# Cross-partition maxima of b0 and Ws0 moved from GpSimd to a TensorE diagonal spread, with the Ws0 row sums started a tile earlier

A Trainium2 kernel in raw Bass, reviewed for correctness before it was run.

## The reference

~~~python
import numpy as np
import jax
import jax.numpy as jnp
def _softmax(x, axis=-1):
    return jax.nn.softmax(x, axis=axis)
def _gelu(x):
    return jax.nn.gelu(x, approximate=True)
def _silu(x):
    return jax.nn.silu(x)
def _sigmoid(x):
    return jax.nn.sigmoid(x)
def _layernorm(x, axis=-1, eps=1e-05):
    m = jnp.mean(x, axis=axis, keepdims=True)
    v = jnp.var(x, axis=axis, keepdims=True)
    return (x - m) / jnp.sqrt(v + eps)
def _scatter_add(tgt, idx, src, axis=0):
    return tgt.at[idx].add(src)
def _segment_sum(src, seg, n):
    return jax.ops.segment_sum(src, seg, n)
kernel_name = 'mk_gnn_resnorm_d1_gnn_r8_fbd0d4'
def setup_inputs(seed: int=0):
    np.random.seed(seed)
    _w = jnp.asarray
    def _rec_inputs():
        import jax
        import jax.numpy as jnp
        _gk = jax.random.key(seed)
        x = -0.0002117 + 1 * jax.random.normal(jax.random.fold_in(_gk, 1), (1250, 1024), jnp.float32)
        src = jax.random.randint(jax.random.fold_in(_gk, 2), (40000,), 0, 1250, jnp.int32)
        dst = jnp.minimum((1250 * jax.random.uniform(jax.random.fold_in(_gk, 3), (40000,)) ** 2.0).astype(jnp.int32), 9999)
        _o = jnp.argsort(dst, stable=True)
        src = src[_o]
        dst = dst[_o]
        return (x, src, dst)
    x, src, dst = _rec_inputs()
    def _L0_gnn_setup():
        import jax, jax.numpy as jnp
        import numpy as np
        N_NODES = 3125
        N_EDGES = 50000
        D = 1024
        def _sage_layer(h, edge_src, edge_dst, deg_inv, W_self, W_neigh, b):
            msg = h[edge_src]
            agg = jax.ops.segment_sum(msg, edge_dst, num_segments=h.shape[0])
            mean = agg * deg_inv[:, None]
            return h @ W_self + mean @ W_neigh + b
        key = jax.random.key(seed)
        ks = jax.random.split(key, 8)
        s = 1.0 / np.sqrt(D)
        return {'x': jax.random.normal(ks[0], (N_NODES, D), dtype=jnp.float32), 'edge_src': jax.random.randint(ks[1], (N_EDGES,), 0, N_NODES, dtype=jnp.int32), 'edge_dst': jax.random.randint(ks[2], (N_EDGES,), 0, N_NODES, dtype=jnp.int32), 'W_self0': jax.random.normal(ks[3], (D, D), dtype=jnp.float32) * s, 'W_neigh0': jax.random.normal(ks[4], (D, D), dtype=jnp.float32) * s, 'b0': jnp.zeros((D,), dtype=jnp.float32), 'W_self1': jax.random.normal(ks[5], (D, D), dtype=jnp.float32) * s, 'W_neigh1': jax.random.normal(ks[6], (D, D), dtype=jnp.float32) * s, 'b1': jnp.zeros((D,), dtype=jnp.float32)}
    _L0_gnn_all = _L0_gnn_setup()
    _L0_gnn_in = {k: v for k, v in _L0_gnn_all.items() if k in ('W_self0', 'W_neigh0', 'b0', 'W_self1', 'W_neigh1', 'b1')}
    del _L0_gnn_all
    return {'x': x, 'src': src, 'dst': dst, 'L0_gnn_W_self0': _L0_gnn_in['W_self0'], 'L0_gnn_W_neigh0': _L0_gnn_in['W_neigh0'], 'L0_gnn_b0': _L0_gnn_in['b0'], 'L0_gnn_W_self1': _L0_gnn_in['W_self1'], 'L0_gnn_W_neigh1': _L0_gnn_in['W_neigh1'], 'L0_gnn_b1': _L0_gnn_in['b1']}
def reference(x, src, dst, L0_gnn_W_self0, L0_gnn_W_neigh0, L0_gnn_b0, L0_gnn_W_self1, L0_gnn_W_neigh1, L0_gnn_b1):
    import jax
    import jax.numpy as jnp
    def _L0_gnn_ref(x, edge_src, edge_dst, W_self0, W_neigh0, b0, W_self1, W_neigh1, b1):
        import jax, jax.numpy as jnp
        import numpy as np
        N_NODES = 3125
        N_EDGES = 50000
        D = 1024
        def _sage_layer(h, edge_src, edge_dst, deg_inv, W_self, W_neigh, b):
            msg = h[edge_src]
            agg = jax.ops.segment_sum(msg, edge_dst, num_segments=h.shape[0])
            mean = agg * deg_inv[:, None]
            return h @ W_self + mean @ W_neigh + b
        N = x.shape[0]
        deg = jax.ops.segment_sum(jnp.ones_like(edge_dst, dtype=x.dtype), edge_dst, num_segments=N)
        deg_inv = 1.0 / jnp.maximum(deg, 1.0)
        h = jax.nn.relu(_sage_layer(x, edge_src, edge_dst, deg_inv, W_self0, W_neigh0, b0))
        out = _sage_layer(h, edge_src, edge_dst, deg_inv, W_self1, W_neigh1, b1)
        return out
    x = _layernorm(x + _L0_gnn_ref(x, src, dst, L0_gnn_W_self0, L0_gnn_W_neigh0, L0_gnn_b0, L0_gnn_W_self1, L0_gnn_W_neigh1, L0_gnn_b1), axis=-1)
    return x
_drawn_inputs = setup_inputs
def setup_inputs(seed=0):
    import zlib
    import numpy as np
    out = dict(_drawn_inputs(seed))
    spreads = {'L0_gnn_b0': (0.0, 0.1), 'L0_gnn_b1': (0.0, 0.1)}
    factors = {}
    for name, (base, spread) in spreads.items():
        noise = np.random.default_rng([zlib.crc32(name.encode()), seed]).standard_normal(out[name].shape)
        drawn = base * np.exp(spread * noise) if base else spread * noise
        out[name] = jnp.asarray(drawn.astype(out[name].dtype))
    for name, factor in factors.items():
        out[name] = (out[name] * factor).astype(out[name].dtype)
    return out
~~~

## The kernel before

This version passed the check below.

Parts that the change does not touch are left out, as marked.

~~~python
from contextlib import ExitStack
import concourse.bass as bass
from concourse import mybir
ALU = mybir.AluOpType
ACT = mybir.ActivationFunctionType
AX = mybir.AxisListType
F32 = mybir.dt.float32
F16 = mybir.dt.float16
BF16 = mybir.dt.bfloat16
I32 = mybir.dt.int32
U16 = mybir.dt.uint16
RMAX = bass.bass_isa.ReduceOp.max
P = 128
WIN = 24
CK = 2
GR = 2
RING = 4
HOT = 8
LOT = 8
def gnn_kernel(nc, x, src, dst, Wn0, Ws0, b0, Wn1, Ws1, b1, out):
    N, D = x.shape
    E = src.shape[0]
    TP = 128
    EP = 125
    JT = -(-N // TP)
    NP = JT * TP
    LAST = N - (JT - 1) * TP
    KT = D // P
    HD = D // 2
    GE = CK * EP
    NG = E // GE
    NWIN = -(-N // WIN)
    NPAD = NP
    HN = JT * WIN
    assert TP == P and NWIN * WIN <= NPAD and D == P * KT and E == GE * NG and HD <= 512 and HN <= 512
    CH = [420, 420, N - 840]
    CO = [0, 420, 840]
    CD = [420, 420, NP - 840]
    DEG = (6, 7, 2)
    SELF = (4, 5, 3)
    BLK = JT * P
    RE = GR * GE
    NR = NG // GR
    GT = 8
    EARLY = 1
    FRONT = 7
    IT = JT // 2
    KEPT = KT - 1
    FIRST = GT * (JT - 1)
    MORE = 3 * GT
    assert FIRST + 2 * GT + (KEPT - 1) // 2 * MORE == NG
    SAME = 7
    HK = KT // 2
    ITEMS = 7
    SLOTS = 8
# ... lines 56 to 62 left out
    SUMS = {5: 0, 6: 1, 3: 2, 7: 3}
# ... lines 64 to 71 left out
    TORDER = (1, 2, 3, 7, 5, 6, 4)
    STEP7 = ((0, 1), (2, 3), (4, 5, 6), ())
    TILES_B = [t for p in range(1, IT) for t in (p, p + IT)] + [0, IT]
# ... lines 75 to 82 left out
    with ExitStack() as ctx:
        def sb(name, shape, dt):
            return ctx.enter_context(nc.sbuf_tensor(name, shape, dt))
        def sem(name):
            return ctx.enter_context(nc.semaphore(name))
# ... lines 88 to 91 left out
        A = sb("A", [P, JT, NPAD], U16)
# ... lines 93 to 107 left out
        S = sb("S", [P, 64], F32)
        nwin_i = sb("nwin_i", [1, 2], I32)
        SG = sb("SG", [P, 2, GR], F32)
# ... lines 111 to 114 left out
        ps = ctx.enter_context(nc.psum_tensor("ps", [P, 8, 512], F32))
# ... lines 116 to 120 left out
        AF = A[:].bitcast(F16)
        A32 = A[:].bitcast(I32)
        QH = HOT * CK * HN
# ... lines 124 to 127 left out
        H = [zflat[:, 2 * k * BLK:2 * (k + 1) * BLK].bitcast(F32) for k in range(KT)]
# ... lines 129 to 132 left out
        WSCUT = 4 * HK * HD
# ... lines 134 to 153 left out
        partial = nc.dram_tensor("partial", [JT, TP, D], F32).ap()
# ... lines 155 to 159 left out
        unread = xz[:, 16 * D:17 * D]
        selfb = wn[:].rearrange("p k h d -> p (k h d)").bitcast(F32)[:, 0:KEPT * N]
        b1bc = zflat[0:TP, 2 * KT * BLK:2 * KT * BLK + 2 * D].bitcast(F32)
        xres = [scratch[0:TP, 2 * i * D:2 * (i + 1) * D].bitcast(F32) for i in range(2)]
        def yrow(p, r):
            if p == 0:
                return xres[r]
            home = wnflat[0:TP] if r == 0 else wsflat[0:TP, WSCUT:]
            return home[:, 2 * p * D:2 * (p + 1) * D].bitcast(F32)
        def raw(w, k, n=1):
            return w[:, k + 1:k + 1 + n].rearrange("p k h d -> p k (h d)").bitcast(F32)
        diags = wn[:, KT].rearrange("p h d -> p (h d)").bitcast(F32)[:, 0:2 * P].rearrange("p (i c) -> p i c", i=2)
        rounded = scratch[0:TP, 0:NPAD]
        left = scratch[0:TP, NPAD:2 * NPAD]
        rest = nc.dram_tensor("rest", [TP, JT, NPAD], F16).ap()
        slices = lohot[0:TP].rearrange("p s c n -> p (s c n)")[:, 0:2 * CD[2]].rearrange("p (i n) -> p i n", i=2)
        def bank(b, n=2):
            return ps[:, b:b + n, :].rearrange("p b c -> p (b c)")
        col = {}
        def c(name, rows=P):
            i = col.setdefault(name, len(col))
            assert i < 64, name
# ... lines 182 to 259 left out
        part_out = [sem(f"part_out{i}") for i in range(2)]
        part_in = [sem(f"part_in{i}") for i in range(IT)]
        y_acc = sem("y_acc")
        rest_made = sem("rest_made")
        rest_step = sem("rest_step")
        rest_stored = sem("rest_stored")
        rest_in = [sem(f"rest_in{i}") for i in range(2)]
        rest_used = sem("rest_used")
        block = ctx.enter_context(nc.Block())
        WN = {"wn0": (wn, ws, Wn0), "ws0": (ws, ws, Ws0)}
        ORDER = ["b0", "ws0", "wn1", "ws1"]
        SPLIT = ["wn0", "ws0", "wn1", "ws1"]
        MC = {"x": 0} | {n: JT + KT * m for m, n in enumerate(SPLIT)}
        def load_weights(eng, name):
            _, buf, dram = WN[name]
            d = dram.rearrange("(k p) d -> p k d", p=P)
            for k in range(0, KT, 2):
                landed = wn0_in[k // 2] if name == "wn0" else w_in[name]
                eng.dma_start(raw(buf, k, 2), d[:, k:k + 2, :]).then_inc(landed, 16)
        def low_part(eng, name, k):
            n = SPLIT.index(name)
            eng.wait_ge(w_high, n * KT + k + 1)
            w, wr, _ = WN[name]
# ... lines 283 to 287 left out
        UNITS, TILES = 3, 3 + 3 * KT
# ... lines 289 to 329 left out
        def _(sp):
# ... lines 331 to 337 left out
            load_weights(sp, "wn0")
            sp.dma_start(b0c[:], b0.rearrange("(f p) -> p f", p=P), allow_slow_non_contiguous=True).then_inc(b0_in, 16)
            sp.wait_ge(w_low, KT)
            load_weights(sp, "ws0")
# ... lines 342 to 374 left out
            for u in range(HK, HK + 2):
                load_raw(sp, 1, u)
            sp.wait_ge(z_low, 4 * IT)
            for n in range(2):
                load_x(n)
# ... lines 380 to 389 left out
            for r in range(2):
                sp.wait_ge(part_out[r], 16 * (IT - 1))
            for p in range(1, IT):
                for r in range(2):
                    sp.dma_start(yrow(p, r), partial[p + r * IT]).then_inc(part_in[p], 16)
            for n in range(JT):
                p, r = n // 2, n % 2
# ... lines 397 to 408 left out
            for r in range(2):
                sp.wait_ge(o_stored[r], 16 * (IT + 1))
        @block.gpsimd
        def _(pool):
# ... lines 413 to 423 left out
            pool.iota(iota_lo[:], [[1, P]], base=0, channel_multiplier=0,
                      allow_small_or_imprecise_dtypes=True).then_inc(consts_ready, 1)
            pool.iota(iota_q[:], [[1, HN]], base=0, channel_multiplier=0,
                      allow_small_or_imprecise_dtypes=True).then_inc(consts_ready, 1)
            pool.memset(A32, 0).then_inc(A_zeroed, 1)
            pool.wait_ge(table_ready, 1)
# ... lines 430 to 443 left out
            def low_ws0(k, step):
# ... lines 445 to 448 left out
                else:
                    pool.wait_ge(ws0_scaled, k + 1)
                    pool.tensor_tensor(ws[:, bass.ds(k, 1), 1, :].rearrange("p k d -> p (k d)"), v,
                                       ws[:, bass.ds(k, 1), 0, :].rearrange("p k d -> p (k d)"),
                                       ALU.subtract).then_inc(w_low, 1)
            def spread(n):
                pool.wait_ge(maxes_ready, n + 1)
                pool.partition_all_reduce(c("all" + ORDER[n]), c("max" + ORDER[n]), P, RMAX).then_inc(max_spread, 1)
            pool.wait_ge(A_zeroed, 1)
            spread(0)
            adds(0)
            adds(1)
            spread(1)
            adds(2)
            pool.wait_ge(scale_ready, 3)
            with pool.Fori(3, 6) as i:
                adds(i)
                for m in range(2):
                    low_ws0(i - 3, m)
            with pool.Fori(6, NG // LOT) as i:
                adds(i)
            with pool.If(nwin > 1):
                with pool.Fori(1, nwin) as w:
                    with pool.Fori(0, NG // RING) as i:
                        for r in range(RING):
                            add(w * NG + RING * i + r, r, False, w * (WIN // 2))
            spread(2)
            spread(3)
            pool.wait_ge(unit_ready, 3 * (KT - 1))
            for k in range(KT):
                ins = pool.memset(H[k][:, N:NP], 0.0)
            ins.then_inc(h_tail_zero, 1)
            pool.wait_ge(b1_in, 16)
            def residual(n):
                pool.wait_ge(x_again[n % 2], 16 * (n // 2 + 1))
                pool.tensor_tensor(xres[n % 2], xres[n % 2], b1bc, ALU.add).then_inc(xb_ready, 1)
            for n in range(JT):
                residual(n)
        @block.tensor
        def _(pe):
# ... lines 489 to 496 left out
            pe.matmul(ps[:, 5, 0:2 * NG], ones[0:NR, :], eb.rearrange("p a g h -> p (a g h)"), start=True,
                      stop=True).then_inc(edges_spread, 1)
            def count(s, r, slot, banks):
                pe.wait_ge(onehots_made, s + 1)
# ... lines 501 to 517 left out
            def turn(j):
# ... lines 519 to 521 left out
                if j == JT - 1:
                    pe.wait_ge(scale_ready, 2)
                elif j >= 3:
                    pe.wait_ge(panel_out, j - 2)
                for k in range(KT):
                    b, o = divmod(k * P, 512)
# ... lines 528 to 530 left out
            def spread_diag(m):
                pe.wait_ge(diag_ready, m + 1)
                pe.matmul(ps[:, 7, m * P:(m + 1) * P], ones[:], diags[:, m, :], start=True,
                          stop=True).then_inc(diag_spread, 1)
            for j in range(3):
                turn(j)
# ... lines 537 to 548 left out
            def panel(i, r, lhs, w, layer):
                t = 2 * i + r
                if layer == 0 and isinstance(t, int) and t < 2:
                    pe.wait_ge(panel_out, JT if t else FRONT)
                else:
                    pe.wait_ge(panel_out, (1 + layer) * JT + t - 1)
                if layer == 1 and isinstance(t, int) and t == 1:
                    pe.wait_ge(pre_ready, 3 * KT)
                s0, n = groups_of(t)
                for k in range(KT):
                    if layer == 0:
                        late = KT // 2 if isinstance(t, int) and t == 1 else 0
                        for g in range(max(k - late, 0) * n // (KT - late), max(k + 1 - late, 0) * n // (KT - late)):
                            count(s0 + g, at(s0, g, RING), at(s0, g, HOT), RING)
                        if isinstance(i, int) and t == 0:
                            pe.wait_ge(w_low, k + 1)
                    elif isinstance(i, int) and t == 0:
                        pe.wait_ge(h_low, 3 * (k + 1))
                        pe.wait_ge(w_low, 2 * KT + k + 1)
                    for a, bs in ((0, (0, 1)), (1, (0,))):
                        for b in bs:
                            for half in range(2):
                                ins = pe.matmul(ps[0:TP, 2 * r + half, :], lhs(a, k, t),
                                                w[:, k, b, half * HD:(half + 1) * HD],
                                                start=(k == 0 and a == 0 and b == 0),
                                                stop=(k == KT - 1 and a == 1))
                ins.then_inc(panel_ready, 1)
            def node_tiles(lhs, w, layer):
                for r in range(2):
                    panel(0, r, lhs, w, layer)
                with pe.Fori(1, IT - 1 + layer) as i:
                    for r in range(2):
                        panel(i, r, lhs, w, layer)
                if layer == 0:
                    for r in range(2):
                        panel(IT - 1, r, lhs, w, layer)
            pe.wait_ge(table_ready, 1)
            nwin = pe.value_load(nwin_i[0:1, 0:1], min_val=1, max_val=NWIN)
            node_tiles(lambda a, k, t: xT[a][:, k, bass.ds(t * TP, TP)], wn, 0)
            def self_part(f, n, b, counts, start, many):
                for k in range(KT):
                    for g in range(start + (KT * n + k) * many // (3 * KT), start + (KT * n + k + 1) * many // (3 * KT)):
                        count(counts + g, g % RING, g % HOT, RING)
                    if isinstance(f, int) and f == 1 and n == 0:
                        pe.wait_ge(w_low, KT + k + 1)
                    for a, h in ((0, 0), (0, 1), (1, 0)):
# ... lines 595 to 598 left out
            for n in range(3):
                if n == 2:
                    pe.wait_ge(panel_out, 2 * JT)
                self_part(1, n, n, FIRST, 0, GT)
            with pe.Fori(1, KT // 2) as v:
# ... lines 604 to 631 left out
            def neighbours(with_rest):
                for n in range(3):
                    if DEG[n] < 3:
                        pe.wait_ge(self_kept, 3 * KEPT)
                    for j in range(JT):
                        if with_rest:
                            r = slice_in(pe, n, j)
                            pe.matmul(ps[:, DEG[n], 0:CD[n]], ones16[0:TP, :], r[:, 0:CD[n]], start=(j == 0),
                                      stop=False).then_inc(rest_used, 1)
                        ins = pe.matmul(ps[:, DEG[n], 0:CD[n]], ones16[0:TP, :], AF[0:TP, j, CO[n]:CO[n] + CD[n]],
                                        start=(j == 0 and not with_rest), stop=(j == JT - 1))
# ... lines 643 to 656 left out
            def product(phase, e):
# ... lines 658 to 660 left out
                if phase == 0:
                    if m == 1 and p >= 2:
                        pe.wait_ge(z_low, 4 * (p - 1))
                    if m in (6, 3, 7):
                        pe.wait_ge(kept_ready, KEEP7.index((p, {6: 1, 3: 5, 7: 6}[m])) + 1)
                    if m == 4:
                        pe.wait_ge(c_made, MADE3.index((p, 7)) + 1)
                else:
                    if m == 1 and p >= 2:
# ... lines 670 to 677 left out
                for k in range(HK):
                    for a, bs in ((0, (0, 1)), (1, (0,))):
                        for w in bs:
                            ins = pe.matmul(ps[:, b, :], slot[:, k, a, :], Tm[m][:, k, w, :],
                                            start=(m in (1, 2, 5) and k == 0 and a == 0 and w == 0),
                                            stop=(k == HK - 1 and a == 1), skip_group_check=True)
                ins.then_inc(product_done, 1)
            for e in range(NP7):
                product(0, e)
                if e == 0:
                    pe.wait_ge(diag_ready, 3)
                    pe.matmul(ps[:, 6, 0:P], ones[:], hdiag, start=True, stop=True).then_inc(diag_spread, 1)
            def tile(n, with_rest):
                t = TILES_B[n]
                g = 6 if n % 2 == 0 else 3
                if n >= 2:
                    pe.wait_ge(y_ready, 2 * n - 2)
                elif n == 1 or with_rest:
                    pe.wait_ge(z_low, 4 * IT)
                if n == 0 and not with_rest:
                    pe.wait_ge(z_low, 4 * (IT - 1))
                if with_rest:
                    for j in range(JT):
# ... lines 701 to 708 left out
                for half, js in (((0, order[:-2]), (1, order[:-2]), (0, order[-2:]), (1, order[-2:])) if n == 0 else
                                 ((0, order), (1, order))):
                    if n == 0 and half == 0 and len(js) == 2:
                        pe.wait_ge(z_low, 4 * IT)
                    for j in js:
                        for b in range(2):
# ... lines 715 to 731 left out
        def _(act):
# ... lines 733 to 739 left out
            for j in range(JT):
                act.wait_ge(x_in[j], 16)
                act.activation(unread[0:TP], xraw[0:TP, j, :], ACT.Abs,
                               accum_out=mx[0:TP, j:j + 1]).then_inc(sums_done, 1)
                act.wait_ge(sums_done, j + 1)
            def xhigh(j):
                act.wait_ge(panel_ready, j + 1)
                act.activation(xT[0][:, :, j * TP:(j + 1) * TP],
                               bank(turned(j)).rearrange("p (k n) -> p k n", n=P)[:, :, 0:TP],
                               ACT.Copy, scale=c("s_x")).then_inc(high_ready, 1)
            act.wait_ge(scale_ready, 1)
            for j in range(FRONT + 1):
                xhigh(j)
            def split(name, k):
                n = SPLIT.index(name)
                if name != "wn0":
                    act.wait_ge(w_low, n * KT + k)
                w, wr, _ = WN[name]
                act.activation(w[:, bass.ds(k, 1), 0, :].rearrange("p k d -> p (k d)"),
                               wr[:, bass.ds(k + 1, 1)].rearrange("p k h d -> p (k h d)").bitcast(F32),
                               ACT.Copy, scale=c("s_" + name)).then_inc(w_high, 1)
            def z0out(a, t):
                return zh[0:TP, 1:KT + 1, a, bass.ds(t * P, P)]
            def row_sums(k):
                act.wait_ge(w_in["ws0"], 16 * KT // 2)
                act.activation(wn[:, KT, 0, :], raw(ws, k).rearrange("p k d -> p (k d)"), ACT.Abs,
                               accum_out=mx[:, MC["ws0"] + k:MC["ws0"] + k + 1]).then_inc(sums_done, 1)
                act.wait_ge(sums_done, JT + k + 1)
            def panels(i, layer, splits=None, sums=False):
                for r in range(2):
                    t = 2 * i + r
                    s0, n = groups_of(t)
                    for g in range(n if layer == 0 else GT):
                        if layer == 0:
                            take(s0 + g, at(s0, g, RING), RING)
                        if splits == "ws0":
                            if isinstance(t, int) and t == JT - 1:
                                if g in (1, 3, 5):
                                    split(splits, KT - 3 + g // 2)
                            elif g == 6:
                                split(splits, t - 4)
                        elif splits and g in (1, 5):
                            split(splits, 4 * i - 8 + 2 * r + g // 4)
                        if sums and g < (3 if r else 5):
                            row_sums(5 * r + g)
                    act.wait_ge(panel_ready, (1 + layer) * JT + t + 1)
                    p = bank(2 * r)[0:TP]
                    if layer == 0:
                        act.activation(z0out(0, t), p.rearrange("p (f c) -> p f c", f=KT), ACT.Copy,
                                       scale=2.0 ** -13).then_inc(high_ready, 1)
                    else:
                        act.activation(z1[0][:, bass.ds(t, 1), :].rearrange("p j d -> p (j d)"), p, ACT.Copy,
                                       scale=c("s_z1", TP)).then_inc(high_ready, 1)
            act.wait_ge(scale_ready, 2)
            for k in range(KT):
                split("wn0", k)
            for j in range(FRONT + 1, JT):
                xhigh(j)
            panels(0, 0)
            panels(1, 0, sums=True)
            act.wait_ge(scale_ready, 3)
            with act.Fori(2, 4) as i:
                panels(i, 0, "ws0")
            panels(4, 0, "ws0")
            act.wait_ge(cs_ready, 1)
            def keep(m, counts, start, many):
                for n in range(3):
                    for g in range(start + n * many // 3, start + (n + 1) * many // 3):
                        take(counts + g, g % RING, RING)
                    act.wait_ge(self_summed, 3 * m + n + 1)
                    act.activation(selfb[:, bass.ds(m * N + CO[n], CH[n])], ps[:, n, 0:CH[n]], ACT.Copy,
                                   scale=c("cs")).then_inc(self_kept, 1)
            keep(0, FIRST, 0, GT)
            with act.Fori(1, KT // 2) as v:
# ... lines 814 to 830 left out
            def t_item(phase, k, i):
# ... lines 832 to 834 left out
                if m in (7, 5, 6, 4):
                    act.wait_ge(t_sum, 4 * (HK * phase + k) + (7, 5, 6, 4).index(m) + 1)
                act.activation(Tm[m][:, k, 0, :], factor(phase, k, m), ACT.Copy,
                               scale=c(("s_wn1", "s_ws1")[phase])).then_inc(t_high, 1)
            def item(phase, e):
                p, m = ORDER7[e]
# ... lines 841 to 843 left out
                if m in SUMS:
                    act.wait_ge(sum_made, SUM7.index((phase, p, m)) + 1)
                act.activation(ring[g % SLOTS][:, :, 0, :], operand(p, m), ACT.Copy).then_inc(item_high, 1)
            def weight_sums(phase, k, dump):
                raw_landed(act, phase, k)
                m = MC[("wn1", "ws1")[phase]] + 2 * k
                for q in range(2):
                    act.activation(dump, wraw[phase][k % 2][:, q, :], ACT.Abs,
                                   accum_out=mx[:, m + q:m + q + 1]).then_inc(max_done, 1)
                    act.wait_ge(max_done, 2 * (HK * phase + k) + q + 1)
            def ws1_sums(k):
                act.wait_ge(ws1_in, 16 * (k + 1))
                for a in range(2):
                    m = MC["ws1"] + 2 * k + a
                    act.activation(ws1dump, ws1raw[:, a * HD:(a + 1) * HD], ACT.Abs,
                                   accum_out=mx[:, m:m + 1]).then_inc(ws1_summed, 1)
                    act.wait_ge(ws1_summed, 2 * k + a + 1)
            for f in range(KT):
                for n in range(3):
# ... lines 863 to 868 left out
                    if q == 0:
                        act.wait_ge(scale_ready, 4)
                    for i in STEP7[q % 4] if 0 <= q < 4 * HK else ():
                        t_item(0, q // 4, i)
# ... lines 873 to 875 left out
            def z_item(i):
# ... lines 877 to 880 left out
                else:
                    act.wait_ge(c_made, MADE3.index((p, m)) + 1)
                if i == 0:
                    act.wait_ge(scale_ready, 6)
                act.activation(z1[0][:, t, half], ps[:, 3 * (p % 2), :] if m == 4 else made[MADE3.index((p, m)) % 2],
                               ACT.Copy,
                               scale=c("s_z1")).then_inc(z_high, 1)
            act.wait_ge(h32_ready, 3 * KT)
            act.wait_ge(h_tail_zero, 1)
            for e in range(1, ITEMS):
                item(0, e)
            for e in range(NP7):
# ... lines 893 to 895 left out
                if m in (1, 5, 6):
                    act.wait_ge(product_done, e + 1)
                    if p:
                        act.wait_ge(c_made, MADE3.index((p - 1, {1: 2, 5: 7, 6: 3}[m])) + 1)
                    act.activation(kept[{1: 0, 5: 1, 6: 2}[m]], ps[:, 3 * (p % 2) + (2 if m == 5 else 0), :],
                                   ACT.Copy).then_inc(kept_ready, 1)
# ... lines 902 to 909 left out
            def root(n):
# ... lines 911 to 916 left out
                act.activation(ln[0:TP, r, 1:2], st[0:TP, r, 3:4], ACT.Sqrt, bias=eps[0:TP],
                               scale=1.0 / D).then_inc(std_ready, 1)
            def normalize(n):
                p, r = n // 2, n % 2
                y = yrow(p, r) if p < IT - 1 else yrow(p, r)[:, 0:HD]
                act.wait_ge(shift_ready, n + 1)
                act.activation(y, y, ACT.Identity, bias=ln[0:TP, r, 3:4],
                               scale=ln[0:TP, r, 2:3]).then_inc(o_ready[0], 1)
            for e in range(NP7):
                p, m = ORDER7[e]
# ... lines 927 to 934 left out
        def _(dve):
# ... lines 936 to 960 left out
            R = 1.5 * 2.0 ** 23
# ... lines 962 to 982 left out
            link(dve.tensor_scalar(base, base, fl[:, 6:7], None, ALU.mult))
            dve.tensor_scalar(base_i[:], basebc[0:1], 0.5, None, ALU.mult).then_inc(table_ready, 1)
            def find_q(step):
                bb = basebc[0:EP].rearrange("p (g h c) -> p h c g", h=GR, c=1).to_broadcast([EP, GR, CK, NR])
# ... lines 987 to 996 left out
            def onehots(s, r, row):
                if not (isinstance(s, int) and s < HOT):
                    dve.wait_ge(counts_ready, s - HOT + 1)
                for k in range(CK):
                    b = (r % GR) * CK + k
                    dve.tensor_scalar(lohot[0:EP, r, k, :], iota_lo[0:EP, :], lo[0:EP, b, bass.ds(row, 1)],
                                      None, ALU.is_equal)
                    ins = dve.tensor_scalar(qhot[0:EP, r, k, :], iota_q[0:EP, :], q[0:EP, b, bass.ds(row, 1)],
                                            None, ALU.is_equal)
                ins.then_inc(onehots_made, 1)
            def pow2(name, source):
                link(dve.tensor_scalar(c("t_" + name), source, 2.0 ** -40, None, ALU.max))
                link(dve.tensor_scalar(c("p_" + name).bitcast(I32), c("t_" + name).bitcast(I32), 0x7F800000, None,
                                       ALU.bitwise_and))
                link(dve.reciprocal(c("r_" + name), c("p_" + name)))
            def scale(name):
                n = ORDER.index(name)
                dve.wait_ge(max_spread, n + 1)
                pow2(name, c("all" + name))
                link(dve.tensor_scalar(c("s_" + name), c("r_" + name), 8192.0 if name == "ws0" else 4096.0, None, ALU.mult))
            def signal(s):
                dve.sem_inc(s, 1)
            def tensor_max(name, n, cols):
                dve.tensor_reduce(c("max" + name), mx[:, cols:cols + n], AX.X, ALU.max).then_inc(maxes_ready, 1)
            def xlow(j):
                dve.wait_ge(high_ready, j + 1)
                dve.scalar_tensor_tensor(xT[1][:, :, j * TP:(j + 1) * TP],
                                         bank(turned(j)).rearrange("p (k n) -> p k n", n=P)[:, :, 0:TP],
                                         c("s_x"), xT[0][:, :, j * TP:(j + 1) * TP],
                                         ALU.mult, ALU.subtract).then_inc(panel_out, 1)
            def spread_max(name, m):
                dve.wait_ge(diag_spread, m + 1)
                link(dve.tensor_reduce(c("all" + name), ps[:, 7, m * P:(m + 1) * P], AX.X, ALU.max))
            def ahead(s0, n):
                for s in range(s0, s0 + n):
                    onehots(s, s % HOT, s // GR)
            dve.wait_ge(sums_done, JT)
            link(dve.tensor_reduce(c("maxx"), mx[:, 0:JT], AX.X, ALU.max))
            dve.tensor_scalar(diags[:, 0, :], ident[:], c("maxx"), None, ALU.mult).then_inc(diag_ready, 1)
            ahead(0, EARLY)
            spread_max("x", 0)
# ... lines 1038 to 1042 left out
            dve.wait_ge(gram_ready, 1)
            dve.tensor_tensor(diags[:, 1, :], ps[:, 6, 0:P], ident[:], ALU.mult).then_inc(diag_ready, 1)
            xlow(FRONT - 1)
            spread_max("wn0", 1)
            root = c("t_wn0").bitcast(I32)
            link(dve.tensor_scalar(c("t_wn0"), c("allwn0"), 2.0 ** -80, None, ALU.max))
            link(dve.tensor_scalar(root, root, 23, None, ALU.logical_shift_right))
            link(dve.tensor_scalar(root, root, 127, None, ALU.add))
            link(dve.tensor_scalar(c("p_wn0").bitcast(I32), root, 1, 23, ALU.logical_shift_right,
                                   ALU.logical_shift_left))
            link(dve.reciprocal(c("r_wn0"), c("p_wn0")))
            link(dve.tensor_scalar(c("s_wn0"), c("r_wn0"), 8192.0, None, ALU.mult))
            signal(scale_ready)
            for k in range(KT):
                low_part(dve, "wn0", k)
            for j in range(FRONT, JT):
                xlow(j)
            dve.wait_ge(b0_in, 16)
            dve.tensor_reduce(c("maxb0"), b0c[:], AX.X, ALU.max,
                              apply_absolute_value=True).then_inc(maxes_ready, 1)
            def low(t, r):
                dve.wait_ge(high_ready, JT + t + 1)
                dve.scalar_tensor_tensor(zh[0:TP, 1:KT + 1, 1, bass.ds(t * P, P)],
                                         bank(2 * r)[0:TP].rearrange("p (f c) -> p f c", f=KT), 2.0 ** -13,
                                         zh[0:TP, 1:KT + 1, 0, bass.ds(t * P, P)],
                                         ALU.mult, ALU.subtract).then_inc(panel_out, 1)
            def z_tile(i, r, extra=None):
                t = 2 * i + r
                s0, n = groups_of(t)
                for g in range(n):
                    if not (isinstance(t, int) and s0 + g < EARLY):
                        onehots(s0 + g, at(s0, g, HOT), (s0 + g) // GR if isinstance(s0, int) else
                                t * (GT // GR) + (g - GT) // GR)
                    if g == 6:
                        low(t - 1, 1 - r)
                    if extra:
                        extra(g)
            def max_ws0(g):
                if g == 4:
                    dve.wait_ge(sums_done, JT + KT)
                    tensor_max("ws0", KT, MC["ws0"])
                if g == 7:
                    scale("ws0")
                    signal(scale_ready)
            def mul(o, a, b, f=1.0):
                link(dve.scalar_tensor_tensor(c(o), c(a), f, c(b), ALU.mult, ALU.mult))
            for t in range(4):
                z_tile(t // 2, t % 2, max_ws0 if t == 3 else None)
            with dve.Fori(2, JT // 2 - 1) as i:
                for r in range(2):
                    z_tile(i, r)
            link(dve.tensor_tensor(c("pw"), c("p_wn0"), c("p_ws0"), ALU.add))
            mul("bound", "p_x", "pw", 4.0)
            dve.wait_ge(max_spread, ORDER.index("b0") + 1)
            link(dve.tensor_tensor(c("bound"), c("bound"), c("allb0"), ALU.add))
            pow2("h", c("bound"))
            link(dve.tensor_scalar(c("s_h"), c("r_h"), 2.0 ** 13, None, ALU.mult))
            mul("cs", "p_x", "p_ws0", 2.0 ** -26)
            mul("cs", "cs", "s_h")
            signal(cs_ready)
            mul("ca", "p_x", "p_wn0", 2.0 ** -13)
            mul("ca", "ca", "s_h")
            link(dve.reciprocal(c("r_ca"), c("ca")))
            link(dve.tensor_scalar(b0h[:], b0c[:], c("s_h"), None, ALU.mult))
            z_tile(JT // 2 - 1, 0, lambda g: low_part(dve, "ws0", {1: 3, 7: 4}[g]) if g in (1, 7) else None)
            z_tile(JT // 2 - 1, 1, lambda g: low_part(dve, "ws0", g // 2 + 4) if g in (2, 4, 6) else None)
            for g in range(GT):
                onehots(FIRST + g, g, (FIRST + g) // GR)
# ... lines 1111 to 1144 left out
            for n in range(3):
                dve.wait_ge(deg_ready, n + 1)
                dve.tensor_scalar(dinvbc[:, CO[n]:CO[n] + CD[n]], ps[:, DEG[n], 0:CD[n]], 1.0, c("r_ca"),
                                  ALU.max, ALU.mult).then_inc(deg_read, 1)
            dve.wait_ge(deg_read, 3)
            def hmax(f, n):
                dve.wait_ge(h32_ready, 3 * f + n + 1)
                dve.tensor_reduce(hmx[:, 3 * f + n:3 * f + n + 1], H[f][:, CO[n]:CO[n] + CH[n]], AX.X,
                                  ALU.max).then_inc(hmax_done, 1)
            def unit(f, n):
                v = 3 * f + n
# ... lines 1156 to 1179 left out
            def s_sum(phase, e):
# ... lines 1181 to 1188 left out
                if m in (6, 3):
                    dve.wait_ge(sum_made, SUM7.index((phase, p, {6: 5, 3: 6}[m])) + 1)
                a, b, op = {5: (Hq[0][:, :, up], Hq[1][:, :, up], ALU.add),
                            6: (operand(p, 5), Hq[0][:, :, lo], ALU.subtract),
# ... lines 1193 to 1246 left out
            item_lows(0, 1)
            s_sum(0, 3)
            dve.wait_ge(hmax_done, 3 * KT)
            link(dve.tensor_reduce(c("maxh"), hmx[:], AX.X, ALU.max))
            dve.tensor_scalar(hdiag, ident[:], c("maxh"), None, ALU.mult).then_inc(diag_ready, 1)
            item_lows(0, 2)
            s_sum(0, 4)
            item_lows(0, 3)
            s_sum(0, 5)
            dve.wait_ge(diag_spread, 3)
            link(dve.tensor_reduce(c("allh"), ps[:, 6, 0:P], AX.X, ALU.max))
            pow2("hs", c("allh"))
            link(dve.tensor_scalar(c("s_z1"), c("r_hs"), 2.0 ** -9, None, ALU.mult))
            signal(scale_ready)
            for e in range(4, ITEMS):
                item_lows(0, e)
            def z_low_part(i):
                p, m = MADE7[i]
                t, half = p + (IT if m in (7, 4) else 0), slice(0, HD) if m in (2, 4) else slice(HD, D)
                dve.wait_ge(z_high, i + 1)
                dve.scalar_tensor_tensor(z1[1][:, t, half], ps[:, 3 * (p % 2), :] if m == 4 else
                                         made[MADE3.index((p, m)) % 2], c("s_z1"), z1[0][:, t, half],
                                         ALU.mult, ALU.subtract).then_inc(z_low, 1)
            for e in range(NP7):
# ... lines 1271 to 1274 left out
                if m in (2, 3, 7):
                    b = 3 * (p % 2) + {2: 1, 3: 2, 7: 0}[m]
                    dve.wait_ge(product_done, e + 1)
                    dve.wait_ge(kept_ready, KEEP7.index((p, {2: 1, 3: 6, 7: 5}[m])) + 1)
                    i = MADE3.index((p, m))
                    if i >= 2:
                        dve.wait_ge(z_low, MADE7.index(MADE3[i - 2]) + 1)
                    dve.tensor_tensor(made[i % 2], ps[:, b, :], kept[{2: 0, 3: 2, 7: 1}[m]],
                                      ALU.add).then_inc(c_made, 1)
# ... lines 1284 to 1372 left out
_INS = ["x", "src", "dst", "L0_gnn_W_neigh0", "L0_gnn_W_self0", "L0_gnn_b0", "L0_gnn_W_neigh1", "L0_gnn_W_self1",
        "L0_gnn_b1"]
def kernel(**inputs):
# ... lines 1376 to 1381 left out
    for name in _INS:
        a = _np.ascontiguousarray(inputs[name])
        arrays[f"in_{name}"] = a
        args.append(nc.dram_tensor(f"in_{name}", a.shape, _mybir.dt.from_np(a.dtype), kind="ExternalInput").ap())
    args.append(nc.dram_tensor("out_0", inputs["x"].shape, _mybir.dt.float32, kind="ExternalOutput").ap())
# ... lines 1387 to 1390 left out
~~~

## The change

The scale for Ws0 and the bound for b0 need a maximum over all 128 partitions, which GpSimd computed with two partition_all_reduce calls, one before and one between its histogram additions. The change puts both per-partition maxima on two diagonals in `wide`. One fp32 matmul by `ones` then spreads them over all partitions into PSUM bank 0 during layer-0 tile 3, and VectorE finishes with two row reductions. ScalarE starts the Ws0 row sums in tile 1, so that they are complete by the middle of tile 2. GpSimd keeps only the reductions for wn1 and ws1.

~~~diff
--- before.py
+++ after.py
@@ -168,8 +168,9 @@
             return home[:, 2 * p * D:2 * (p + 1) * D].bitcast(F32)
         def raw(w, k, n=1):
             return w[:, k + 1:k + 1 + n].rearrange("p k h d -> p k (h d)").bitcast(F32)
         diags = wn[:, KT].rearrange("p h d -> p (h d)").bitcast(F32)[:, 0:2 * P].rearrange("p (i c) -> p i c", i=2)
+        wide = wn[:, KT, 1].bitcast(F32)[:, 0:2 * P]
         rounded = scratch[0:TP, 0:NPAD]
         left = scratch[0:TP, NPAD:2 * NPAD]
         rest = nc.dram_tensor("rest", [TP, JT, NPAD], F16).ap()
         slices = lohot[0:TP].rearrange("p s c n -> p (s c n)")[:, 0:2 * CD[2]].rearrange("p (i n) -> p i n", i=2)
@@ -266,9 +267,9 @@
         rest_in = [sem(f"rest_in{i}") for i in range(2)]
         rest_used = sem("rest_used")
         block = ctx.enter_context(nc.Block())
         WN = {"wn0": (wn, ws, Wn0), "ws0": (ws, ws, Ws0)}
-        ORDER = ["b0", "ws0", "wn1", "ws1"]
+        ORDER = ["wn1", "ws1"]
         SPLIT = ["wn0", "ws0", "wn1", "ws1"]
         MC = {"x": 0} | {n: JT + KT * m for m, n in enumerate(SPLIT)}
         def load_weights(eng, name):
             _, buf, dram = WN[name]
@@ -454,12 +455,10 @@
             def spread(n):
                 pool.wait_ge(maxes_ready, n + 1)
                 pool.partition_all_reduce(c("all" + ORDER[n]), c("max" + ORDER[n]), P, RMAX).then_inc(max_spread, 1)
             pool.wait_ge(A_zeroed, 1)
-            spread(0)
             adds(0)
             adds(1)
-            spread(1)
             adds(2)
             pool.wait_ge(scale_ready, 3)
             with pool.Fori(3, 6) as i:
                 adds(i)
@@ -471,10 +470,10 @@
                 with pool.Fori(1, nwin) as w:
                     with pool.Fori(0, NG // RING) as i:
                         for r in range(RING):
                             add(w * NG + RING * i + r, r, False, w * (WIN // 2))
-            spread(2)
-            spread(3)
+            spread(0)
+            spread(1)
             pool.wait_ge(unit_ready, 3 * (KT - 1))
             for k in range(KT):
                 ins = pool.memset(H[k][:, N:NP], 0.0)
             ins.then_inc(h_tail_zero, 1)
@@ -559,8 +558,13 @@
                     if layer == 0:
                         late = KT // 2 if isinstance(t, int) and t == 1 else 0
                         for g in range(max(k - late, 0) * n // (KT - late), max(k + 1 - late, 0) * n // (KT - late)):
                             count(s0 + g, at(s0, g, RING), at(s0, g, HOT), RING)
+                        if isinstance(t, int) and t == 3 and k == KT - 2:
+                            pe.wait_ge(panel_out, JT + 3)
+                            pe.wait_ge(diag_ready, 3)
+                            pe.matmul(ps[:, 0, 0:2 * P], ones[:], wide, start=True, stop=True).then_inc(
+                                diag_spread, 1)
                         if isinstance(i, int) and t == 0:
                             pe.wait_ge(w_low, k + 1)
                     elif isinstance(i, int) and t == 0:
                         pe.wait_ge(h_low, 3 * (k + 1))
@@ -573,11 +577,12 @@
                                                 start=(k == 0 and a == 0 and b == 0),
                                                 stop=(k == KT - 1 and a == 1))
                 ins.then_inc(panel_ready, 1)
             def node_tiles(lhs, w, layer):
-                for r in range(2):
-                    panel(0, r, lhs, w, layer)
-                with pe.Fori(1, IT - 1 + layer) as i:
+                for t in range(4):
+                    panel(t // 2, t % 2, lhs, w, layer)
+                pe.wait_ge(scale_ready, 3)
+                with pe.Fori(2, IT - 1 + layer) as i:
                     for r in range(2):
                         panel(i, r, lhs, w, layer)
                 if layer == 0:
                     for r in range(2):
@@ -684,9 +689,9 @@
                 ins.then_inc(product_done, 1)
             for e in range(NP7):
                 product(0, e)
                 if e == 0:
-                    pe.wait_ge(diag_ready, 3)
+                    pe.wait_ge(diag_ready, 4)
                     pe.matmul(ps[:, 6, 0:P], ones[:], hdiag, start=True, stop=True).then_inc(diag_spread, 1)
             def tile(n, with_rest):
                 t = TILES_B[n]
                 g = 6 if n % 2 == 0 else 3
@@ -764,9 +769,9 @@
                 act.wait_ge(w_in["ws0"], 16 * KT // 2)
                 act.activation(wn[:, KT, 0, :], raw(ws, k).rearrange("p k d -> p (k d)"), ACT.Abs,
                                accum_out=mx[:, MC["ws0"] + k:MC["ws0"] + k + 1]).then_inc(sums_done, 1)
                 act.wait_ge(sums_done, JT + k + 1)
-            def panels(i, layer, splits=None, sums=False):
+            def panels(i, layer, splits=None, sums={}):
                 for r in range(2):
                     t = 2 * i + r
                     s0, n = groups_of(t)
                     for g in range(n if layer == 0 else GT):
@@ -779,10 +784,10 @@
                             elif g == 6:
                                 split(splits, t - 4)
                         elif splits and g in (1, 5):
                             split(splits, 4 * i - 8 + 2 * r + g // 4)
-                        if sums and g < (3 if r else 5):
-                            row_sums(5 * r + g)
+                        if (r, g) in sums:
+                            row_sums(sums[r, g])
                     act.wait_ge(panel_ready, (1 + layer) * JT + t + 1)
                     p = bank(2 * r)[0:TP]
                     if layer == 0:
                         act.activation(z0out(0, t), p.rearrange("p (f c) -> p f c", f=KT), ACT.Copy,
@@ -794,10 +799,10 @@
             for k in range(KT):
                 split("wn0", k)
             for j in range(FRONT + 1, JT):
                 xhigh(j)
-            panels(0, 0)
-            panels(1, 0, sums=True)
+            panels(0, 0, sums={(1, 5): 0, (1, 6): 1, (1, 7): 2})
+            panels(1, 0, sums={(0, g): 3 + g for g in range(KT - 3)})
             act.wait_ge(scale_ready, 3)
             with act.Fori(2, 4) as i:
                 panels(i, 0, "ws0")
             panels(4, 0, "ws0")
@@ -1012,9 +1017,9 @@
             def scale(name):
                 n = ORDER.index(name)
                 dve.wait_ge(max_spread, n + 1)
                 pow2(name, c("all" + name))
-                link(dve.tensor_scalar(c("s_" + name), c("r_" + name), 8192.0 if name == "ws0" else 4096.0, None, ALU.mult))
+                link(dve.tensor_scalar(c("s_" + name), c("r_" + name), 4096.0, None, ALU.mult))
             def signal(s):
                 dve.sem_inc(s, 1)
             def tensor_max(name, n, cols):
                 dve.tensor_reduce(c("max" + name), mx[:, cols:cols + n], AX.X, ALU.max).then_inc(maxes_ready, 1)
@@ -1057,10 +1062,9 @@
                 low_part(dve, "wn0", k)
             for j in range(FRONT, JT):
                 xlow(j)
             dve.wait_ge(b0_in, 16)
-            dve.tensor_reduce(c("maxb0"), b0c[:], AX.X, ALU.max,
-                              apply_absolute_value=True).then_inc(maxes_ready, 1)
+            link(dve.tensor_reduce(c("maxb0"), b0c[:], AX.X, ALU.max, apply_absolute_value=True))
             def low(t, r):
                 dve.wait_ge(high_ready, JT + t + 1)
                 dve.scalar_tensor_tensor(zh[0:TP, 1:KT + 1, 1, bass.ds(t * P, P)],
                                          bank(2 * r)[0:TP].rearrange("p (f c) -> p f c", f=KT), 2.0 ** -13,
@@ -1079,11 +1083,17 @@
                         extra(g)
             def max_ws0(g):
                 if g == 4:
                     dve.wait_ge(sums_done, JT + KT)
-                    tensor_max("ws0", KT, MC["ws0"])
+                    link(dve.tensor_reduce(c("maxws0"), mx[:, MC["ws0"]:MC["ws0"] + KT], AX.X, ALU.max))
+                    dve.tensor_scalar(wide[:, 0:P], ident[:], c("maxb0"), None, ALU.mult)
+                    dve.tensor_scalar(wide[:, P:2 * P], ident[:], c("maxws0"), None, ALU.mult).then_inc(diag_ready, 1)
                 if g == 7:
-                    scale("ws0")
+                    dve.wait_ge(diag_spread, 3)
+                    dve.tensor_reduce(c("allb0"), ps[:, 0, 0:P], AX.X, ALU.max)
+                    link(dve.tensor_reduce(c("allws0"), ps[:, 0, P:2 * P], AX.X, ALU.max))
+                    pow2("ws0", c("allws0"))
+                    link(dve.tensor_scalar(c("s_ws0"), c("r_ws0"), 8192.0, None, ALU.mult))
                     signal(scale_ready)
             def mul(o, a, b, f=1.0):
                 link(dve.scalar_tensor_tensor(c(o), c(a), f, c(b), ALU.mult, ALU.mult))
             for t in range(4):
@@ -1092,9 +1102,8 @@
                 for r in range(2):
                     z_tile(i, r)
             link(dve.tensor_tensor(c("pw"), c("p_wn0"), c("p_ws0"), ALU.add))
             mul("bound", "p_x", "pw", 4.0)
-            dve.wait_ge(max_spread, ORDER.index("b0") + 1)
             link(dve.tensor_tensor(c("bound"), c("bound"), c("allb0"), ALU.add))
             pow2("h", c("bound"))
             link(dve.tensor_scalar(c("s_h"), c("r_h"), 2.0 ** 13, None, ALU.mult))
             mul("cs", "p_x", "p_ws0", 2.0 ** -26)
@@ -1252,9 +1261,9 @@
             item_lows(0, 2)
             s_sum(0, 4)
             item_lows(0, 3)
             s_sum(0, 5)
-            dve.wait_ge(diag_spread, 3)
+            dve.wait_ge(diag_spread, 4)
             link(dve.tensor_reduce(c("allh"), ps[:, 6, 0:P], AX.X, ALU.max))
             pow2("hs", c("allh"))
             link(dve.tensor_scalar(c("s_z1"), c("r_hs"), 2.0 ** -9, None, ALU.mult))
             signal(scale_ready)
~~~

## The check

The check is the build for the chip, then a run in the instruction-level simulator with its race detector on. The run must end, and the outputs must be finite and agree with the reference within bounds. The ways it can end:

A. it passes
B. a data race: two accesses to the same memory (SBUF, PSUM or DRAM) that nothing orders, a PSUM bank conflict among them
C. a semaphore race: a wait that different increments can meet, or an increment or clear that is not ordered with a wait and can change what the wait sees
D. deadlock or hang: instructions wait on each other for ever, whether the build finds the cycle, the simulator stops, or the run times out
E. NaN or inf turns up in an output or on the way
F. wrong values: finite, but they differ from the reference by more than the check allows
G. a read of memory that was never written or still holds another tile's data, or an access out of bounds
H. the build refuses the kernel: no space, an operand or instruction that the hardware rules do not allow, or a check of the builder such as low-precision accumulation
I. the chip stops the program with an error

## The review, before the run

**Bank 0, the riskiest reuse.** Tile 2 (r=0) fills banks 0 and 1; tile 3 fills 2 and 3.
- The new matmul writes `ps[:, 0, 0:2 * P]` in tile 3 at k=6, after `pe.wait_ge(panel_out, JT + 3)`.
- `panel_out` gets 10 from `xlow`, then one per `low(t)`, so 13 means `low(2)` has finished. `low(2)` itself waited for `high_ready` 13, so ScalarE's read of tile 2 is over too.
- Bank 0's accumulation group is closed. The open groups sit in banks 2 and 3, and the Trainium skill's PSUM page limits what a starting matmul clears to its own bank.
- VectorE reads bank 0 after `diag_spread` 3. Tile 4 would overwrite it, but `pe.wait_ge(scale_ready, 3)` now stands before the loop. That signal follows linked operations that come after both reductions.

**Deadlock around tile 3.** With s0=16, PE has issued counts 16..22 before its new waits.
- VectorE supplies `diag_ready` 3 at g=4 and `low(2)` at g=6. It waits for `diag_spread` 3 only at g=7, after onehots 23.
- At g=4 it needs `sums_done` 18. ScalarE reaches that at tile 2, g=4, after take 12, whose onehots are long made.
- `low(2)` needs only panel 2 and ScalarE's copy of it.
- GpSimd's `adds(2)` needs group 23, which PE counts at k=7 after the spread. The spread does not need `adds(2)`. There is no cycle.

**Row sums.** The maps give indices 0, 1, 2 in tile 1 at g=5, 6, 7, and 3..7 in tile 2 at g=0..4. That is eight in order, matching `act.wait_ge(sums_done, JT + k + 1)`.
- This needs eight groups in tile 1, and `groups_of` is not shown. `FIRST` = 72, the row formula `t * (GT // GR) + (g - GT) // GR` and `low(0)` at g=6 fit s0=(t-1)*8, with none in tile 0.
- Seven groups in tile 1 would leave `sums_done` one short and hang ScalarE. This place deserves the least trust.
- The Ws0 load depends only on `w_low` 8, reached before any panel, so the earlier wait cannot close a loop.

**`wide`.** It covers float columns 8704..8959 of `wn`.
- The row-sum dump is `wn[:, KT, 0, :]`, columns 8192..8703, and is disjoint. `diags` lies in that same dump half; its last use precedes `scale_ready` 2, which ScalarE awaits.
- `selfb` ends at 8750 and overlaps 46 columns. `keep` runs after ScalarE's wait on `scale_ready` 3, hence after PE's read.
- All 256 columns are written before the read, so no NaN enters. Panel weights occupy rows 0..7 only.

**Semaphore renumbering.**
- `diag_ready` and `diag_spread`: x, wn0, wide and h are 1 to 4, and both h waits moved to 4.
- `maxes_ready` and `max_spread`: wn1 and ws1 are 1 and 2, matching `ORDER` and `spread(0)`, `spread(1)`.
- `scale_ready` keeps its numbering. The spread has integer guards t==3 and k==6, so it runs once.

**Lost ordering edges.** GpSimd's additions no longer follow the b0 reduction, and VectorE no longer learns of `adds(1)` through `max_spread`. The additions need the zeroed A and the taken counts. ScalarE already reused count slots before `scale_ready` 3, so those waits must be independent. `low_ws0` still follows `scale_ready` 3.

**Same-engine hazards.** The Trainium skill's VectorE page says that a dependent operation needs a wait. `maxb0`, `maxws0` and `allws0` are linked. The unlinked `allb0` precedes the linked `allws0` on the in-order engine, and its reader comes much later.

**Unrolling tiles 2 and 3 on PE.** ScalarE and VectorE already call `groups_of` with these integers. The ring slots agree, and `late` applies only to t==1.

**Shapes and numerics.** The matmul has 256 fp32 columns, within one bank. Each output column sums one nonzero and 127 zeros, as already done for x and h. Both maxima end in a power-of-two scale with the same constants as before.

A 79%, B 5%, C 2%, D 6%, E 1%, F 3%, G 2%, H 2%, I 0%

Forecast: A.

## The result

The version passed the check. It also gave the right result on a Trainium2 chip.

## An earlier try

An earlier version of this change failed with a data race:

~~~text
PsumBankConflict: PSUM bank conflict (core 0): Activation READ(ps) and the earlier PE WRITE(ps) both use PSUM bank 7, partitions 0-31, and nothing orders them: the earlier instruction is PE instruction #374 and engine Activation is only synchronized with PE instructions through #357. Two engines may not access one 2048-byte PSUM bank within the same 32-partition quadrant at the same time, reads included and whether or not their bytes overlap (here partitions 0-127 on PE and 0-127 on Activation): the bank is one single-ported RAM per partition and the hardware does not arbitrate. On trn2 the NEFF runs to completion and NRT reports TRAINIUM_NC_ERROR_TYPE_PSUM_COLLISION (NRT_EXEC_COMPLETED_WITH_ERR, code 1004), a colliding read can return corrupted data and a colliding Activation or DVE write is mostly dropped; measured for every pairing of a PE write, an Activation read or write and a DVE read or write in one block, clean across quadrants and across banks. Order the two with a semaphore wait, or put them on different banks. (neuron-cc's scheduler fences such pairs, in a pass concourse does not run; Tile serializes the accesses to each PSUM bank.)
[cut]
~~~

From that version to this one:

~~~diff
--- before.py
+++ after.py
@@ -553,38 +553,40 @@
                     pe.wait_ge(panel_out, (1 + layer) * JT + t - 1)
                 if layer == 1 and isinstance(t, int) and t == 1:
                     pe.wait_ge(pre_ready, 3 * KT)
                 s0, n = groups_of(t)
                 for k in range(KT):
                     if layer == 0:
                         late = KT // 2 if isinstance(t, int) and t == 1 else 0
                         for g in range(max(k - late, 0) * n // (KT - late), max(k + 1 - late, 0) * n // (KT - late)):
                             count(s0 + g, at(s0, g, RING), at(s0, g, HOT), RING)
-                        if isinstance(t, int) and t == 3 and k == HK + 1:
+                        if isinstance(t, int) and t == 3 and k == KT - 2:
+                            pe.wait_ge(panel_out, JT + 3)
                             pe.wait_ge(diag_ready, 3)
-                            pe.matmul(ps[:, 7, 2 * P:4 * P], ones[:], wide, start=True, stop=True).then_inc(
+                            pe.matmul(ps[:, 0, 0:2 * P], ones[:], wide, start=True, stop=True).then_inc(
                                 diag_spread, 1)
                         if isinstance(i, int) and t == 0:
                             pe.wait_ge(w_low, k + 1)
                     elif isinstance(i, int) and t == 0:
                         pe.wait_ge(h_low, 3 * (k + 1))
                         pe.wait_ge(w_low, 2 * KT + k + 1)
                     for a, bs in ((0, (0, 1)), (1, (0,))):
                         for b in bs:
                             for half in range(2):
                                 ins = pe.matmul(ps[0:TP, 2 * r + half, :], lhs(a, k, t),
                                                 w[:, k, b, half * HD:(half + 1) * HD],
                                                 start=(k == 0 and a == 0 and b == 0),
                                                 stop=(k == KT - 1 and a == 1))
                 ins.then_inc(panel_ready, 1)
             def node_tiles(lhs, w, layer):
                 for t in range(4):
                     panel(t // 2, t % 2, lhs, w, layer)
+                pe.wait_ge(scale_ready, 3)
                 with pe.Fori(2, IT - 1 + layer) as i:
                     for r in range(2):
                         panel(i, r, lhs, w, layer)
                 if layer == 0:
                     for r in range(2):
                         panel(IT - 1, r, lhs, w, layer)
             pe.wait_ge(table_ready, 1)
             nwin = pe.value_load(nwin_i[0:1, 0:1], min_val=1, max_val=NWIN)
             node_tiles(lambda a, k, t: xT[a][:, k, bass.ds(t * TP, TP)], wn, 0)
@@ -1081,20 +1083,20 @@
                         extra(g)
             def max_ws0(g):
                 if g == 4:
                     dve.wait_ge(sums_done, JT + KT)
                     link(dve.tensor_reduce(c("maxws0"), mx[:, MC["ws0"]:MC["ws0"] + KT], AX.X, ALU.max))
                     dve.tensor_scalar(wide[:, 0:P], ident[:], c("maxb0"), None, ALU.mult)
                     dve.tensor_scalar(wide[:, P:2 * P], ident[:], c("maxws0"), None, ALU.mult).then_inc(diag_ready, 1)
                 if g == 7:
                     dve.wait_ge(diag_spread, 3)
-                    dve.tensor_reduce(c("allb0"), ps[:, 7, 2 * P:3 * P], AX.X, ALU.max)
-                    link(dve.tensor_reduce(c("allws0"), ps[:, 7, 3 * P:4 * P], AX.X, ALU.max))
+                    dve.tensor_reduce(c("allb0"), ps[:, 0, 0:P], AX.X, ALU.max)
+                    link(dve.tensor_reduce(c("allws0"), ps[:, 0, P:2 * P], AX.X, ALU.max))
                     pow2("ws0", c("allws0"))
                     link(dve.tensor_scalar(c("s_ws0"), c("r_ws0"), 8192.0, None, ALU.mult))
                     signal(scale_ready)
             def mul(o, a, b, f=1.0):
                 link(dve.scalar_tensor_tensor(c(o), c(a), f, c(b), ALU.mult, ALU.mult))
             for t in range(4):
                 z_tile(t // 2, t % 2, max_ws0 if t == 3 else None)
             with dve.Fori(2, JT // 2 - 1) as i:
                 for r in range(2):
~~~

## Which parts matter

Each of these was run through the same check:

- the change without its part at lines 458 to 563 (from `spread(0)`) of the kernel before: was refused by the build ("IndexError: list index out of range /   line 1393, in kernel: gnn_kernel(nc, *args) /   line 412, in gnn_kernel: @block.gpsimd")
- the change without its part at lines 577 to 688 (from `for r in range(2):`) of the kernel before: deadlocked ("DeadlockException: Deadlock detected! / simulate(): machine quiescent with 11 timeline(s) still parked — deadlock: /   core 0 I-1325: parked on SemWait { wait: SyncWait { sync_type: semaphore, id: 146, ant_name: Some("scale_ready"), wait_mode: sem_ge_imm, wait_value: Some(3), wait_reg: None }, receive_overhead_ns: 8 }")
- the change without its part at lines 1083 to 1256 (from `tensor_max("ws0", KT, MC["ws0"])`) of the kernel before: was refused by the build ("ValueError: 'ws0' is not in list /   line 1094, in _: z_tile(t // 2, t % 2, max_ws0 if t == 3 else None) /   line 1083, in z_tile: extra(g)")

## Why

**Which bank the spread uses.** The earlier try decides this place. It put the same matmul on `ps[:, 7, 2 * P:4 * P]` and failed with a bank 7 conflict between an Activation read and an earlier PE write, with Activation "only synchronized with PE instructions through #357" and the write at #374. The tool names no code line for either access; the spread is the bank 7 write that the change adds in this stretch. ScalarE's panel copies in this stretch read banks 0 to 3, so the likely reader is the count evacuation `take`, whose body is left out. Free columns do not help, because the rule covers the whole bank. The passing version moves the matmul to bank 0, whose readers are known.

**Before the write to bank 0.** Tile 2 left its result in banks 0 and 1. ScalarE reads it into `z0out`, then VectorE reads it in `low(2)`. `panel_out` gets 10 from `xlow` and one per `low`, so `pe.wait_ge(panel_out, JT + 3)` means 13: `low(2)` is done, and it had itself waited for ScalarE's `high_ready` 13. Panel 3's own wait is only 12, which covers `low(1)`. Without the added line the spread could overwrite tile 2 (not run). With `JT + 4`, PE would wait for `low(3)`, which needs the panel PE is still computing (not run).

**After the read of bank 0.** Tile 4's own wait is `panel_out` 13, already met. `pe.wait_ge(scale_ready, 3)` orders its matmuls behind both reductions, because VectorE signals only after linked operations that follow them. A second chain seems to exist. At k=0, PE first counts group 24 and waits for `onehots_made` 25, which VectorE reaches after the reductions. No run leaves out the `scale_ready` line alone, so it is not shown to be necessary.

**Emitting the spread at all.** The guard is `isinstance(t, int) and t == 3`, so tile 3 must be unrolled. The run without the part from line 577, which also puts PE's h wait on `diag_ready` back to 3, shows this.
- On VectorE, `dve.wait_ge(diag_spread, 3)` stands before `signal(scale_ready)`.
- On ScalarE, `act.wait_ge(scale_ready, 3)` stands after `panels(1, 0, ...)`; on GpSimd the same wait stands after `adds(2)`.
- On PE, tile 3 is again a trip of `Fori(1, ...)`, so no spread is built and `diag_spread` stops at 2.

By the code, VectorE then waits for PE's missing increment, and ScalarE and GpSimd wait for VectorE's signal. The one printed timeline is parked on `scale_ready` 3; the other ten are not printed.

**Semaphore numbers.** The new spread takes value 3 of `diag_ready` and `diag_spread`, so the h spread moves to 4 on both sides. Had those waits stayed at 3, PE could read `hdiag`, and VectorE bank 6, too early (not run). The other two left-out runs were refused by the build with `list index out of range` and `'ws0' is not in list`. They show that `ORDER` must change together with the `spread` calls and with VectorE's `scale("ws0")` call, and nothing about ordering.

**Row sums.** VectorE waits for `sums_done` 18. The pass shows that all eight sums are issued, so tile 1 does have the groups 5, 6 and 7 that the map names.

**`wide`.** It shares 46 float columns with the last kept block of `selfb`. ScalarE writes `selfb` only after `scale_ready` 3, which follows PE's read of `wide`.

**Not settled.** The step from the earlier try changed the bank, the k index and two waits together. No run separates them.

## On a chip

A simulator pass rests on the detector's model of which accesses are ordered, while the Trainium skill's PSUM page says that the hardware does not arbitrate a bank collision and that colliding reads mostly return wrong data. The reported Trainium2 run gave the right result; the number of runs is not shown. Any ordering across other timings rests on the waits in the code.

## The review in hindsight

The forecast was right. The deciding step was to count `panel_out` to 13 and tie it to both readers of tile 2: "`low(2)` itself waited for `high_ready` 13, so ScalarE's read of tile 2 is over too." With the wait before tile 4, that closed both sides of the bank 0 reuse, the kind of conflict the earlier try hit on bank 7.

The place it trusted least, the group count of tile 1, depended on a left-out helper. It stated what a shortfall would do, and the passing run closes the doubt.

Its remark "The spread has integer guards t==3 and k==6, so it runs once" is correct, and its note on unrolling checks the ring slots and `late`. It does not spell out that this guard makes the unrolling compulsory, as the deadlocked run shows. That is an omission in the account and did not affect the forecast.

## What to carry to other kernels

When a small matmul borrows a PSUM bank, list every engine that reads or writes that bank, even in other columns; the earlier try failed on a bank conflict, which the tool reports whether or not the bytes overlap. Check that no accumulation group is still open in it. Then find the waits, with counted values, that cover every earlier access by another engine and, before the bank's next use, every new read. When an instruction is guarded by a Python integer test, check that the trip it names is unrolled: with tile 3 back in a runtime loop, the kernel deadlocked.
